# A change to a kernel

A Trainium2 kernel in raw Bass. Each change is traced through the code before it is run; then its result is given, and at the end why.

## The inputs

The reference program's inputs, by name, type and shape:

~~~text
x: float32 [128, 32, 256]
ctx_1024: float32 [128, 257, 256]
L0_xattn_Wq: float32 [256, 256]
L0_xattn_bq: float32 [256]
L0_xattn_Wk: float32 [256, 256]
L0_xattn_bk: float32 [256]
L0_xattn_Wv: float32 [256, 256]
L0_xattn_bv: float32 [256]
L0_xattn_Wo: float32 [256, 256]
L0_xattn_bo: float32 [256]
L0_attn_q_w: float32 [256, 256]
L0_attn_q_b: float32 [256]
L0_attn_k_w: float32 [256, 256]
L0_attn_k_b: float32 [256]
L0_attn_v_w: float32 [256, 256]
L0_attn_v_b: float32 [256]
L0_attn_o_w: float32 [256, 256]
L0_attn_o_b: float32 [256]
L0_attn_qn_scale: float32 [256]
L0_attn_kn_scale: float32 [256]
L0_ffn_gate_w: float32 [256, 8]
L0_ffn_gate_b: float32 [8]
L0_ffn_w1: float32 [8, 256, 1024]
L0_ffn_b1: float32 [8, 1024]
L0_ffn_w2: float32 [8, 1024, 256]
L0_ffn_b2: float32 [8, 256]
~~~

## The kernel

This version passes the check below. Parts that the changes do not touch are left out, as marked.

~~~python
from contextlib import ExitStack
import numpy as np
import concourse.bass as bass
from concourse import mybir
F32 = mybir.dt.float32
F32R = mybir.dt.float32r
BF16 = mybir.dt.bfloat16
I32 = mybir.dt.int32
ALU = mybir.AluOpType
ACT = mybir.ActivationFunctionType
AX = mybir.AxisListType
P = 128
B, L, D = 128, 32, 256
# ... lines 14 to 16 left out
H, HD = 16, 16
C = D // P
TB = P // L
T = B * L // P
HH = H // C
MT = H * L // P
E, CAP, F = 8, 160, 1024
FT = F // P
CR = CAP - P
ROW = 2 * D + 2
# ... lines 27 to 33 left out
NCONST = _at
# ... lines 35 to 58 left out
HI, LO = 0, 1
def floor0(count):
    return max(count, 0) if isinstance(count, int) else count
def build(nc, a, out):
    ctx = ExitStack()
    with ctx:
# ... lines 65 to 70 left out
        slots = nc.dram_tensor("slots", (E * CAP, ROW), F32, kind="Internal").ap()
        wq, wk, wv, wo, av, ao = (sb(n, [P, C, D]) for n in ("wq", "wk", "wv", "wo", "av", "ao"))
        aqk = sb("aqk", [P, C, 2 * D])
        gw = sb("gw", [P, C, E])
        const = sb("const", [P, NCONST])
        wk_p, wv_p, av_p = (sb(n, [P, 2, C, D], F32R) for n in ("wk_p", "wv_p", "av_p"))
        aqk_p = sb("aqk_p", [P, 2, C, 2 * D], F32R)
        k = {n: const[:, lo:hi] for n, (lo, hi) in CONST.items()}
        tri_bf, ones_bf = sb("tri_bf", [P, P], BF16), sb("ones_bf", [P, P], BF16)
        b_q, b_k, b_v = (sb(n, [P, C]) for n in ("b_q", "b_k", "b_v"))
        qn, kn = sb("qn", [P, C]), sb("kn", [P, C])
        r_o, r_v2, r_o2 = (sb(n, [P, D]) for n in ("r_o", "r_v2", "r_o2"))
        r_qk = sb("r_qk", [P, 2 * D])
        r_g = sb("r_g", [P, E])
        ctxT = sb("ctxT", [P, 2, C, 2, S])
        lastT = sb("lastT", [P, C, B])
        ctx_p = sb("ctx_p", [P, 2, 2, C, SM], F32R)
        klast = sb("klast", [P, C, B])
        klast_p = sb("klast_p", [P, 2, C, B], F32R)
        vlast = sb("vlast", [P, T, C, TB])
        kT = sb("kT", [P, 2, 2, C, SE], F32R)
        vv = sb("vv", [P, 2, C, D])
        xq, xn, xnT, qT = sb("xq", [P, D]), sb("xn", [P, D]), sb("xnT", [P, C, P]), sb("qT", [P, C, P])
# ... lines 94 to 105 left out
        qbd2 = sb("qbd2", [P, C, HH, P])
        v2 = sb("v2", [P, D])
        th, tabs, sneg = (sb(n, [P, 2 * D]) for n in ("th", "tabs", "sneg"))
        wbd = sb("wbd", [P, H, P])
        ssum, att2 = sb("ssum", [P, C, P]), sb("att2", [P, C, P])
        row = sb("row", [P, ROW])
# ... lines 112 to 119 left out
        seen = sb("seen", [P, E], BF16)
# ... lines 121 to 124 left out
        w1 = sb("w1", [P, 2, C, F])
        w2 = sb("w2", [P, 2, FT, D])
        b1, b2 = sb("b1", [P, E, FT]), sb("b2", [P, E, C])
        ra, rb = sb("ra", [P, 2, ROW]), sb("rb", [CR, 2, ROW])
        disp = sb("disp", [P, C, CAP])
        hid = sb("hid", [P, FT, CAP])
        eo = sb("eo", [P, C, CAP])
        fa, fb = sb("fa", [P, 2, D]), sb("fb", [CR, 2, D])
        score = ps("score", [P, MT, 512])
        kps, vps = ps("kps", [P, C, SM]), ps("vps", [P, C, D])
        shared = ps("shared", [P, 512])
# ... lines 136 to 142 stand in the diff
            xrb_done o1_ps x1_step x1_done x1_pow y1_done sq_done rms_step rrms_done x1b_done y1t_ps y1T_done
            qk_ps qk_done qkc_done qks_done rope_done v2_ps v2_done qkt_ps qkT_done qbd2_in s2_ps sig_done
            sm_ps sm_step ssum_done pv2_ps ext2_step att2_done o2_ps x2_step x2_done x2_pow y2_done x2_out
            y2t_ps y2T_done g_ps route_step logit_done ex_done oh_done cum_ps pos_step cum_read seen_done pos_done
            slot_step slot_done sent slots_init slots_zero away_done top_done att_tmp
            th_done relu_done sneg_exp
            ra_in0 ra_in1 w1_in0 w1_in1 ffb_in dt_ps dt_evac h_ps hid_done eo_ps eo_done et_ps fin_done fin_out0 fin_out1
            wparts_hi wparts_done klast_hi klast_parts ctx_hi ctx_parts qbd_hi qbd_parts k_lo y1T_hi y1T_parts
# ... lines 151 to 156 left out
        def tiles(*, loop, body):
            for i in range(3):
                body(i)
            with loop(3, T - 1) as i:
                body(i)
            body(T - 1)
            body(T)
            body(T + 1)
        def stages(i):
# ... lines 166 to 186 stand in the diff
                for c in range(C):
                    sp.dma_start(ctxT[:, r, c], a["ctxT"][c * P:(c + 1) * P, bass.ds(b, 2), :]).then_inc(ctx_in[r], 16)
            def load_x(dst, t, done):
                sp.dma_start(dst[:, :], a["x"][bass.ds(P * t, P), :]).then_inc(s[done], 16)
            def send_diag(src, dst, done):
                for h in range(HH):
                    sp.dma_start(dst(h), src(h)).then_inc(s[done], 16)
            def send_queries(t):
                sp.wait_ge(s["qT_done"], t + 1)
                settle(sp)
                sp.wait_ge(s["qbd_parts"], floor0(TB * t))
                settle(sp)
# ... lines 199 to 215 stand in the diff
                if q:
                    load_ctx(i + 1, 1)
# ... lines 218 to 223 stand in the diff
                if s2:
                    sp.wait_ge(s["x2_done"], i - 1)
                    sp.dma_start(out[bass.ds(P * (i - 2), P), :], row[:, D:2 * D]).then_inc(s["x2_out"], 16)
            tiles(loop=sp.Fori, body=body)
            sp.wait_ge(s["sent"], 16 * T)
            def load_rows(e, r):
                sp.dma_start(ra[:, r, :], slots[bass.ds(CAP * e, P), :]).then_inc(s[f"ra_in{r}"], 16)
                sp.dma_start(rb[:, r, :], slots[bass.ds(CAP * e + P, CR), :]).then_inc(s[f"ra_in{r}"], 16)
            def load_expert(e, r):
                sp.dma_start(w1[:, r], a["w1"][bass.ds(e, 1), :, :].rearrange("a (c p) f -> p (a c) f", c=C)
                             ).then_inc(s[f"w1_in{r}"], 16)
                sp.dma_start(w2[:, r], a["w2"][bass.ds(e, 1), :, :].rearrange("a (t p) d -> p (a t) d", t=FT)
                             ).then_inc(s[f"w1_in{r}"], 16)
            for r in range(2):
                load_rows(r, r)
            with sp.Fori(0, E // 2 - 1) as i:
                for r in range(2):
                    sp.wait_ge(s["et_ps"], 2 * i + r + 1)
                    settle(sp)
                    load_expert(2 * i + r + 2, r)
                    sp.wait_ge(s[f"fin_out{r}"], 32 * i + 32)
                    load_rows(2 * i + r + 2, r)
            for r in range(2):
                sp.wait_ge(s[f"fin_out{r}"], 32 * (E // 2))
            sp.wait_ge(s["x2_out"], 16 * T)
# ... lines 249 to 262 stand in the diff
                    last = nc.tensor.transpose(sh_c[:, c], xn[:, c * P:(c + 1) * P], k["ident"])
                last.then_inc(s["qt_ps"], 1)
            def project_queries(t):
                pe.wait_ge(s["xnT_done"], t + 1)
                for c in range(C):
                    for n in range(C):
                        last = mm(sh_c[:, c], wq[:, n, c * P:(c + 1) * P], xnT[:, n, :], start=n == 0, stop=n == C - 1)
                last.then_inc(s["q_ps"], 1)
            def keys(t, j):
                b, g = TB * t + j, j % 2
                pe.wait_ge(s["ctx_parts"], b + 1)
                pe.wait_ge(s["k_lo"], b)
                for c in range(C):
                    for n in range(C):
                        for x, y in PASSES:
                            last = mm(kps[:, c, :], wk_p[:, x, n, c * P:(c + 1) * P], ctx_p[:, g, y, n, :],
                                      start=(n, x) == (0, LO), stop=(n, y) == (C - 1, LO))
                last.then_inc(s["k_done"], 1)
# ... lines 281 to 327 left out
            def last_probs(t):
                pe.wait_ge(s["plast_done"], TB * (t + 1))
                for c in range(C):
                    for g in range(2):
                        last = mm(sh_c[:, c], k["spread"][:, g * P:(g + 1) * P],
                                  plast[:, 2 * c + g, :, :].rearrange("p j q -> p (j q)"), start=g == 0, stop=g == 1)
                last.then_inc(s["ll_ps"], 1)
            def project_out(x, w, ready, t, done):
                pe.wait_ge(s[ready], t + 1)
                for c in range(C):
                    last = mm(shared[:, 0:D], x[:, c, :], w[:, c, :], start=c == 0, stop=c == C - 1)
                last.then_inc(s[done], 1)
            def transpose_rows(x, ready, t, done):
                pe.wait_ge(s[ready], t + 1)
                for c in range(C):
# ... lines 343 to 348 stand in the diff
                        last = mm(shared[:, :], y1T_p[:, x, c, :], aqk_p[:, y, c, :],
                                  start=(c, x) == (0, LO), stop=(c, y) == (C - 1, LO))
                last.then_inc(s["qk_ps"], 1)
            def project_v2(t):
                pe.wait_ge(s["y1T_parts"], t + 1)
                for c in range(C):
                    for x, y in PASSES:
                        last = mm(shared[:, 0:D], y1T_p[:, x, c, :], av_p[:, y, c, :],
                                  start=(c, x) == (0, LO), stop=(c, y) == (C - 1, LO))
# ... lines 358 to 378 left out
            def weighted_values2(t):
                pe.wait_ge(s["v2_done"], t + 1)
                for c in range(C):
                    for g in range(4):
                        last = mm(shared[32 * g:32 * g + 32, c * D:(c + 1) * D], v2[:, c * P + 32 * g:c * P + 32 * g + 32],
                                  wbd[:, 8 * c + 2 * g:8 * c + 2 * g + 2, :].rearrange("p h n -> p (h n)"),
                                  start=True, stop=True)
                last.then_inc(s["pv2_ps"], 1)
            def gate(t):
                pe.wait_ge(s["y2T_done"], t + 1)
                for c in range(C):
                    last = mm(shared[:, 0:E], y2T[:, c, :], gw[:, c, :], start=c == 0, stop=c == C - 1)
                last.then_inc(s["g_ps"], 1)
            def positions(t):
                pe.wait_ge(s["oh_done"], t + 1)
                pe.wait_ge(s["seen_done"], t + 1)
# ... lines 395 to 418 stand in the diff
                    (1, 0): q and (lambda: (turn("qT_done", i + 2), project_queries(i + 1))),
                    (1, 1): s1 and (lambda: (turn("y1T_done", t1 + 1), transpose_rows(y1, "y1_done", t1, "y1t_ps"))),
                    (1, 2): s2 and (lambda: (turn("sm_step", 2 * (t2 + 1)), weight_sums(t2))),
                    (1, 3): s2 and (lambda: (turn("ext2_step", 2 * (t2 + 1)), weighted_values2(t2))),
                    (2, 0): s1 and (lambda: (turn("qk_done", t1 + 1), project_qk(t1))),
                    (2, 2): s2 and (lambda: (turn("x2_step", 3 * t2 + 1), project_out(att2, ao, "att2_done", t2, "o2_ps"))),
                    (2, 3): s1 and (lambda: (turn("qkT_done", t1 + 1), transpose_qk(t1))),
# ... lines 426 to 432 stand in the diff
                        between[j, place]()
                for j in range(TB):
# ... lines 435 to 439 left out
                    if ahead:
                        keys(ta, ja)
# ... lines 442 to 446 left out
                        transpose_probs(i, j)
                    short(j, 3)
# ... lines 449 to 454 stand in the diff
            turn("dt_evac", 0)
            def expert(i, r):
# ... lines 457 to 459 left out
                for c in range(C):
                    nc.tensor.transpose(dps[:, c, 0:P], ra[:, r, c * P:(c + 1) * P], k["ident"])
                    last = nc.tensor.transpose(dps[:, c, P:CAP], rb[:, r, c * P:(c + 1) * P],
# ... lines 463 to 465 left out
                pe.wait_ge(s[f"w1_in{r}"], 32 * (i + 1))
                for f in range(FT):
                    if f % 3 == 0:
                        pe.wait_ge(s["hid_done"], floor0(FT * (e - 1) + min(f + 3, FT)))
# ... lines 470 to 475 left out
                for c in range(C):
                    for f in range(FT):
                        if c == 0:
                            pe.wait_ge(s["hid_done"], FT * e + f + 1)
# ... lines 480 to 485 left out
                for c in range(C):
                    nc.tensor.transpose(kps[:, 0, c * P:(c + 1) * P], eo[:, c, 0:P], k["ident"])
                    last = nc.tensor.transpose(vps[0:CR, 0, c * P:(c + 1) * P], eo[:, c, P:CAP], k["ident"])
# ... lines 489 to 491 left out
            with pe.Fori(1, E // 2) as i:
                expert(i, 0)
                expert(i, 1)
# ... lines 495 to 512 stand in the diff
            def exps(t, j):
                b = TB * t + j
                act.wait_ge(s["plast_done"], b)
                for c in range(C):
                    act.wait_ge(s["max_done"], 2 * b + c + 1)
                    for g in range(2):
                        m = 2 * c + g
                        last = af(prob[:, m, :], score[:, m, 0:S], ACT.Exp, bias=nmx[:, m:m + 1], scale=1.0,
                                  accum_out=esum[:, m:m + 1])
                    last.then_inc(s["exp_done"], 1)
            def keys(t, j):
                b = TB * t + j
                act.wait_ge(s["k_done"], b + 1)
                act.wait_ge(s["s_done"], floor0(2 * (b - 1)))
                for c in range(C):
                    last = af(kT[:, j % 2, HI, c, 0:SM], kps[:, c, :], ACT.Identity, bias=b_k[:, c:c + 1], scale=1.0)
                last.then_inc(s["k_evac"], 1)
            def context_hi(t, j):
# ... lines 531 to 533 left out
                af(ctx_p[:, g, HI, :, :], ctxT[:, r, :, g, 0:SM], ACT.Copy).then_inc(s["ctx_hi"], 1)
# ... lines 535 to 541 left out
            def values(t, j):
# ... lines 543 to 545 left out
                af(vv[:, j % 2], vps[:, :, :], ACT.Copy).then_inc(s["v_evac"], 1)
            def probsT(t, j):
                b = TB * t + j
                act.wait_ge(s["pt_done"], 2 * b + 2)
                af(probT[:, 1, :, :].rearrange("p n x -> p (n x)"), score[:, 2, :], ACT.Copy).then_inc(s["ptb_evac"], 1)
            def squares(t):
                act.wait_ge(s["y1_done"], t + 1)
                act.wait_ge(s["rms_step"], t)
                af(sq[:, :], y1[:, :], ACT.Square, scale=float(1 / np.sqrt(D)), accum_out=msq[:, 0:1]).then_inc(s["sq_done"], 1)
            def sigmoid_tanh(t):
                act.wait_ge(s["s2_ps"], t + 1)
                act.wait_ge(s["sig_done"], TB * t)
                af(th[:, :], shared[:, :], ACT.Tanh, scale=float(SCALE / 2)).then_inc(s["th_done"], 1)
                af(sneg[:, :], shared[:, :], ACT.Relu, scale=-1.0).then_inc(s["relu_done"], 1)
            def sigmoid_exp(t):
                act.wait_ge(s["th_done"], t + 1)
                act.wait_ge(s["relu_done"], t + 1)
                af(tabs[:, :], th[:, :], ACT.Abs)
                af(sneg[:, :], sneg[:, :], ACT.Exp, scale=float(-SCALE)).then_inc(s["sneg_exp"], 1)
            def gate_exp(t):
# ... lines 566 to 583 stand in the diff
                t1, t2 = i - 1, i - 2
# ... lines 585 to 590 stand in the diff
                        exps(i, j)
                    if ahead:
                        keys(ta, ja)
                    if j == 0 and s2:
                        sigmoid_tanh(t2)
                    if j == 1 and s1:
                        squares(t1)
                        copy_rows(y1T[:, :, :], sh_c, "y1t_ps", t1, "y1T_done")
                    if ahead and j < 3:
                        queries_hi(ta, ja)
                    if j == 3 and s2:
                        gate_exp(t2)
# ... lines 603 to 614 left out
                    if j == 2 and s1:
                        act.wait_ge(s["qbd2_in"], 16 * HH * t1)
# ... lines 617 to 619 left out
            act.wait_ge(s["ffb_in"], 32)
            def hidden(e):
                act.wait_ge(s["eo_ps"], e)
                for f in range(FT):
                    if f % 3 == 0:
                        act.wait_ge(s["h_ps"], 3 * e + f // 3 + 1)
                    af(hid[:, f, :], hps[f // 3][:, f % 3, :], ACT.Gelu_apprx_tanh,
                       bias=b1[:, bass.ds(e, 1), f:f + 1].rearrange("p a b -> p (a b)"), scale=1.0).then_inc(s["hid_done"], 1)
            hidden(0)
            with act.Fori(1, E) as e:
                hidden(e)
        @block.vector
        def _(dve):
# ... lines 633 to 654 stand in the diff
                settle(dve)
                v.bn_aggr(mv[n][:, :], stat[n][:, :]).then_inc(s[step], 1)
                dve.wait_ge(s[step], base + 2)
# ... lines 658 to 661 left out
                v.tensor_scalar(ve["q"][:, :], mv["q"][:, 1:2], 1e-5, None, ALU.add).then_inc(s["xn_stat"], 1)
            def norm_x_apply(t):
                dve.wait_ge(s["xn_pow"], t + 1)
# ... lines 665 to 673 stand in the diff
                for c in range(C):
                    last = v.scalar_tensor_tensor(kT[:, j % 2, LO, c, 0:SM], kps[:, c, :], b_k[:, c:c + 1],
                                                  kT[:, j % 2, HI, c, 0:SM].bitcast(F32), ALU.add, ALU.subtract)
                last.then_inc(s["k_lo"], 1)
            def queries(t):
                dve.wait_ge(s["q_ps"], t + 1)
                dve.wait_ge(s["qbd_in"], 16 * HH * t)
                for c in range(C):
                    last = v.tensor_scalar(qT[:, c, :], sh_c[:, c], b_q[:, c:c + 1], None, ALU.add)
# ... lines 683 to 703 left out
            def extract(t):
                dve.wait_ge(s["pv_done"], TB * (t + 1))
                v.tensor_scalar(att[:, :, :], gather[:, :, 0, :], k["even"], None, ALU.mult).then_inc(s["ext_step"], 1)
# ... lines 707 to 709 left out
            def attended(t):
                dve.wait_ge(s["att_tmp"], t + 1)
# ... lines 712 to 716 left out
            def last_values(t):
                dve.wait_ge(s["ll_ps"], t + 1)
                v.tensor_tensor(alast[:, :, :].rearrange("p c (j q) -> p (c j) q", j=TB),
                                shared[:, 0:C * P].rearrange("p (x q) -> p x q", q=L),
                                vlast[:, bass.ds(t, 1), :, :].rearrange("p a c j -> p (a c j)").unsqueeze(2)
                                .to_broadcast([P, C * TB, L]), ALU.mult).then_inc(s["att_tmp"], 1)
            def residual1(t):
# ... lines 724 to 726 left out
                v.tensor_tensor(x1[:, :], shared[:, 0:D], xr[:, :], ALU.add).then_inc(s["x1_step"], 1)
# ... lines 728 to 739 left out
            def evac_qk(t):
                dve.wait_ge(s["qk_ps"], t + 1)
                dve.wait_ge(s["rrms_done"], t + 1)
                v.scalar_tensor_tensor(qk[:, :], shared[:, :], rrms[:, 0:1], r_qk[:, :], ALU.mult, ALU.add
                                       ).then_inc(s["qk_done"], 1)
                dve.wait_ge(s["qk_done"], t + 1)
                v.tensor_tensor(qkc[:, :].rearrange("p (h d) -> p h d", d=HD), qk[:, :].rearrange("p (h d) -> p h d", d=HD),
                                k["cos"].unsqueeze(1).to_broadcast([P, 2 * H, HD]), ALU.mult).then_inc(s["qkc_done"], 1)
            def rope_add(t):
                dve.wait_ge(s["qkc_done"], t + 1)
                dve.wait_ge(s["qks_done"], t + 1)
                v.tensor_tensor(qk[:, :], qkc[:, :], qks[:, :], ALU.add).then_inc(s["rope_done"], 1)
            def evac_v2(t):
# ... lines 753 to 758 stand in the diff
                    v.scalar_tensor_tensor(wbd[b, :, b], tabs[b, :].rearrange("p (h q) -> p h q", h=H), 1.0,
                                           sneg[b, :].rearrange("p (h q) -> p h q", h=H), ALU.add, ALU.mult
                                           ).then_inc(s["sig_done"], 1)
            def sums2(t):
                dve.wait_ge(s["sm_ps"], t + 1)
                v.tensor_scalar(ssum[:, :, :], sh_pair[:, :, 0, :], k["even"], 2e-8, ALU.mult, ALU.add).then_inc(s["sm_step"], 1)
                dve.wait_ge(s["sm_step"], 2 * t + 1)
                v.scalar_tensor_tensor(ssum[:, :, :], sh_pair[:, :, 1, :], k["odd"], ssum[:, :, :], ALU.mult, ALU.add
# ... lines 767 to 770 left out
            def extract2(t):
                dve.wait_ge(s["pv2_ps"], t + 1)
                v.tensor_scalar(att2[:, :, :], sh_pair[:, :, 0, :], k["even"], None, ALU.mult).then_inc(s["ext2_step"], 1)
                dve.wait_ge(s["ext2_step"], 2 * t + 1)
                v.scalar_tensor_tensor(att2[:, :, :], sh_pair[:, :, 1, :], k["odd"], att2[:, :, :], ALU.mult, ALU.add
                                       ).then_inc(s["ext2_step"], 1)
                dve.wait_ge(s["ext2_step"], 2 * t + 2)
                dve.wait_ge(s["ssum_done"], t + 1)
# ... lines 779 to 784 stand in the diff
            def residual2_stats(t):
                dve.wait_ge(s["x2_step"], 3 * t + 1)
                v.bn_stats(stat["2"][:, :], row[:, D:2 * D]).then_inc(s["x2_step"], 1)
# ... lines 788 to 792 left out
            def norm2(t):
                dve.wait_ge(s["x2_pow"], t + 1)
                v.tensor_scalar(row[:, 0:D], row[:, D:2 * D], mv["2"][:, 0:1], rstd["2"][:, 0:1], ALU.subtract, ALU.mult
                                ).then_inc(s["y2_done"], 1)
            def logits(t):
                dve.wait_ge(s["g_ps"], t + 1)
                v.tensor_tensor(logit[:, :], shared[:, 0:E], r_g[:, :], ALU.add).then_inc(s["route_step"], 1)
                dve.wait_ge(s["route_step"], 5 * t + 1)
                v.tensor_reduce(nlm[:, :], logit[:, :], AX.X, ALU.max, negate=True).then_inc(s["logit_done"], 1)
            def choose(t):
                dve.wait_ge(s["ex_done"], t + 1)
                v.reciprocal(rse[:, :], se[:, :]).then_inc(s["route_step"], 1)
                dve.wait_ge(s["route_step"], 5 * t + 2)
                v.tensor_scalar(pr[:, :], ex[:, :], rse[:, 0:1], None, ALU.mult).then_inc(s["route_step"], 1)
                dve.wait_ge(s["route_step"], 5 * t + 3)
                v.tensor_reduce(row[:, 2 * D:2 * D + 1], pr[:, :], AX.X, ALU.max).then_inc(s["route_step"], 1)
                dve.wait_ge(s["route_step"], 5 * t + 4)
                v.scalar_tensor_tensor(eqr[:, :], pr[:, :], row[:, 2 * D:2 * D + 1], k["rank"], ALU.is_equal, ALU.mult
                                       ).then_inc(s["route_step"], 1)
                dve.wait_ge(s["route_step"], 5 * t + 5)
                dve.wait_ge(s["slot_done"], t)
                v.tensor_reduce(top[:, :], eqr[:, :], AX.X, ALU.max).then_inc(s["top_done"], 1)
                dve.wait_ge(s["top_done"], t + 1)
                v.tensor_scalar(oh[:, :], eqr[:, :], top[:, 0:1], None, ALU.is_equal).then_inc(s["oh_done"], 1)
            def position(t):
                dve.wait_ge(s["cum_ps"], t + 1)
                dve.wait_ge(s["oh_done"], t + 1)
                v.tensor_tensor(cumoh[:, :], shared[:, 0:E], oh[:, :], ALU.mult).then_inc(s["cum_read"], 1)
                v.tensor_tensor(seen[:, :], seen[:, :], oh[:, :], ALU.add).then_inc(s["seen_done"], 1)
# ... lines 822 to 836 stand in the diff
                t1, t2 = i - 1, i - 2
                for j in range(TB):
                    if j == 0 and s1:
# ... lines 840 to 845 stand in the diff
                        last_values(t1)
                    if j == 1 and s1:
                        norm1(t1)
                    if j == 1 and q:
                        queries(i + 1)
                    if j == 2 and s1:
                        evac_qk(t1)
                    if xa:
                        normalise(i, j)
                    if j == 0:
                        if s1:
                            attended(t1)
                        if q:
                            norm_x_apply(i + 1)
                    if j == 1 and s2:
# ... lines 861 to 867 stand in the diff
                        residual1(t1)
                    if j == 1 and s2:
                        sums2(t2)
                    if j == 2 and s2:
                        residual2(t2)
                    if j == 2 and s1:
# ... lines 874 to 879 stand in the diff
                        sigmoid_blocks(t2, (0, 1))
                    if j == 1 and s2:
                        inverse2(t2)
                        extract2(t2)
# ... lines 884 to 894 stand in the diff
                e = 2 * i + r
                dve.wait_ge(s["dt_ps"], e + 1)
                v.tensor_copy(disp[:, :, :].rearrange("p c n -> p (c n)"), dps).then_inc(s["dt_evac"], 1)
# ... lines 898 to 903 left out
                v.scalar_tensor_tensor(fa[:, r, :], kps[:, 0, :], ra[:, r, 2 * D:2 * D + 1], ra[:, r, D:2 * D],
                                       ALU.mult, ALU.add)
                v.scalar_tensor_tensor(fb[:, r, :], vps[0:CR, 0, :], rb[:, r, 2 * D:2 * D + 1], rb[:, r, D:2 * D],
                                       ALU.mult, ALU.add).then_inc(s["fin_done"], 1)
            def b2_of(e, c):
                return b2[:, bass.ds(e, 1), c:c + 1].rearrange("p a b -> p (a b)")
            dve.wait_ge(s["ffb_in"], 32)
# ... lines 911 to 916 left out
        def _(pool):
            g = nc.gpsimd
            def power(n, ready, count, t, done):
                pool.wait_ge(s[ready], count)
# ... lines 921 to 925 left out
            def context_lo(t, j):
                b, r, g_ = TB * t + j, j // 2, j % 2
                pool.wait_ge(s["ctx_hi"], b + 1)
                g.tensor_tensor(ctx_p[:, g_, LO, :, :], ctxT[:, r, :, g_, 0:SM], ctx_p[:, g_, HI, :, :].bitcast(F32),
                                ALU.subtract).then_inc(s["ctx_parts"], 1)
            def queries_lo(t, j):
                b = TB * t + j
                pool.wait_ge(s["qbd_hi"], b + 1)
                g.tensor_tensor(qbd_p[:, j % 2, LO, :, :], qbd[:, :, j, :, :].rearrange("p c h q -> p c (h q)"),
                                qbd_p[:, j % 2, HI, :, :].bitcast(F32), ALU.subtract).then_inc(s["qbd_parts"], 1)
            def rows_parts(t):
# ... lines 937 to 939 left out
                g.tensor_copy(y1T_p[:, HI], y1T[:, :, :]).then_inc(s["y1T_hi"], 1)
# ... lines 941 to 943 left out
            def last_prob(t, j):
# ... lines 945 to 948 left out
                g.tensor_tensor(plast[:, :, j, :], k["diag"].unsqueeze(1).to_broadcast([P, MT, L]),
                                prob[:, :, SM:S].to_broadcast([P, MT, L]), ALU.mult).then_inc(s["plast_done"], 1)
            def residual_bias(t):
                pool.wait_ge(s["xr_in"], 16 * (t + 1))
                g.tensor_tensor(xr[:, :], xr[:, :], r_o[:, :], ALU.add).then_inc(s["xrb_done"], 1)
# ... lines 954 to 968 left out
            def residual_bias2(t):
                pool.wait_ge(s["y1_done"], t + 1)
                pool.wait_ge(s["x2_step"], floor0(3 * (t - 1) + 1))
                g.tensor_tensor(x1b[:, :], x1[:, :], r_o2[:, :], ALU.add).then_inc(s["x1b_done"], 1)
            def slot_numbers(t):
# ... lines 974 to 977 left out
                g.tensor_scalar(token[:, :], away[:, :], -float(E * CAP), None, ALU.add).then_inc(s["slot_step"], 1)
# ... lines 979 to 981 left out
                g.tensor_copy(row[:, 2 * D + 1:ROW].bitcast(I32), token[:, :]).then_inc(s["slot_step"], 1)
                g.tensor_tensor(slot[:, :], first[:, :], pos[:, :], ALU.add).then_inc(s["slot_step"], 1)
                pool.wait_ge(s["slot_step"], 7 * t + 4)
                g.tensor_tensor(off[:, :], slot[:, :], away[:, :], ALU.subtract).then_inc(s["slot_step"], 1)
                pool.wait_ge(s["slot_step"], 7 * t + 5)
                settle(pool)
                g.tensor_scalar(kept[:, :], pos[:, :], float(CAP), off[:, 0:1], ALU.is_le, ALU.mult).then_inc(s["slot_step"], 1)
# ... lines 989 to 993 left out
                g.tensor_copy(sloti[:, :], slotf[:, :]).then_inc(s["slot_done"], 1)
                g.tensor_scalar(away[:, :], away[:, :], float(P), None, ALU.add).then_inc(s["away_done"], 1)
# ... lines 996 to 1021 stand in the diff
                for j in range(TB):
                    if xa and (j < TB - 1 or q):
                        last_key(*((i, j + 1) if j < TB - 1 else (i + 1, 0)))
                    if j == 0 and q:
                        power("q", "xn_stat", 3 * (i + 2), i + 1, "xn_pow")
                    if j == 0 and s1:
                        residual_bias(t1)
                    if j == 2 and s1:
                        rope_sin(t1)
                    if xa and j < TB - 1:
                        queries_lo(i, j + 1)
# ... lines 1033 to 1085 left out
~~~

## The check

Each version is built for the chip and then run in the instruction-level simulator with its race detector on. The run must end, and the outputs must be finite and agree with the reference within bounds. A version can fail by a data race, a semaphore race, a deadlock, NaN or inf, wrong values, a read of memory that it has not written, or a refusal by the build. The simulator fills memory that was never written with NaN and refuses most reads of bytes that still belong to an earlier tile.

## Change 1, to the kernel above

~~~diff
--- before.py
+++ after.py
@@ -136,7 +136,7 @@
         gather = ps("gather", [P, C, 2, P])
         sh_c = shared[:, 0:C * P].rearrange("p (c n) -> p c n", c=C)
         sh_pair = shared[:, :].rearrange("p (c g n) -> p c g n", c=C, g=2)
-        names = """const_in weights_in w_done bf_consts scaled zeroed klast_done vlast_done last_ps_free last_ps
+        names = """const_in wq_in wkv_in weights_in bf_consts scaled zeroed klast_done vlast_done last_ps
             xq_in xr_in xn_stat xn_pow xn_done qt_ps xnT_done q_ps qT_done qbd_in
             k_done k_evac klast_cp v_done v_evac s_done max_done exp_done rsum_done norm_done plast_done
             pt_done pta_evac ptb_evac pv_done ll_ps ext_step att_done
@@ -166,21 +166,10 @@
             if not isinstance(i, int):
                 return True, True, True, True
             return i <= T - 2, i <= T - 1, 1 <= i <= T, 2 <= i
+        def once(t, n=0):
+            return isinstance(t, int) and t == n
         @block.sync
         def _(sp):
-            sp.dma_start(const[:, :], a["const"]).then_inc(s["const_in"], 16)
-            for dst, src in ((wk, "Wk"), (wq, "Wq"), (wv, "Wv"), (wo, "Wo"), (av, "v_w"), (ao, "o_w")):
-                sp.dma_start(dst[:], a[src].rearrange("(c p) n -> p c n", c=C)).then_inc(s["weights_in"], 16)
-            sp.dma_start(aqk[:, :, 0:D], a["q_w"].rearrange("(c p) n -> p c n", c=C)).then_inc(s["weights_in"], 16)
-            sp.dma_start(aqk[:, :, D:2 * D], a["k_w"].rearrange("(c p) n -> p c n", c=C)).then_inc(s["weights_in"], 16)
-            sp.dma_start(gw[:], a["gate_w"].rearrange("(c p) n -> p c n", c=C)).then_inc(s["weights_in"], 16)
-            for dst, src in ((b_q, "bq"), (b_k, "bk"), (b_v, "bv"), (qn, "qn"), (kn, "kn")):
-                sp.dma_start(dst[:, :], a[src].rearrange("(c p) -> p c", c=C),
-                             allow_slow_non_contiguous=True).then_inc(s["weights_in"], 16)
-            for dst, src in ((r_o[:, :], "bo"), (r_v2[:, :], "v_b"), (r_o2[:, :], "o_b"),
-                             (r_qk[:, 0:D], "q_b"), (r_qk[:, D:2 * D], "k_b"), (r_g[:, :], "gate_b")):
-                sp.dma_start(dst, a[src].partition_broadcast(P)).then_inc(s["weights_in"], 16)
-            sp.dma_start(lastT[:], a["lastT"].rearrange("(c p) b -> p c b", c=C)).then_inc(s["weights_in"], 16)
             def load_ctx(t, r):
                 sp.wait_ge(s["ctx_parts"], floor0(TB * t + 2 * r - 2))
                 b = TB * t + 2 * r
@@ -199,17 +188,34 @@
                 send_diag(lambda h: qT[HD * h:HD * (h + 1), :, :].rearrange("p c (j q) -> p c j q", j=TB),
                           lambda h: qbd[HD * h:HD * (h + 1), :, :, h, :], "qbd_in")
             load_x(xq, 0, "xq_in")
+            sp.dma_start(const[:, :], a["const"]).then_inc(s["const_in"], 16)
+            sp.dma_start(wq[:], a["Wq"].rearrange("(c p) n -> p c n", c=C)).then_inc(s["wq_in"], 16)
             load_ctx(0, 0)
+            sp.dma_start(b_q[:, :], a["bq"].rearrange("(c p) -> p c", c=C),
+                         allow_slow_non_contiguous=True).then_inc(s["wq_in"], 16)
             load_ctx(0, 1)
+            sp.wait_ge(s["zeroed"], 1)
+            send_queries(0)
+            for dst, src in ((qn, "qn"), (kn, "kn")):
+                sp.dma_start(dst[:, :], a[src].rearrange("(c p) -> p c", c=C),
+                             allow_slow_non_contiguous=True).then_inc(s["weights_in"], 16)
+            for dst, src in ((aqk[:, :, 0:D], "q_w"), (aqk[:, :, D:2 * D], "k_w"), (av[:], "v_w"), (wo[:], "Wo"),
+                             (ao[:], "o_w"), (gw[:], "gate_w")):
+                sp.dma_start(dst, a[src].rearrange("(c p) n -> p c n", c=C)).then_inc(s["weights_in"], 16)
+            for dst, src in ((r_o[:, :], "bo"), (r_v2[:, :], "v_b"), (r_o2[:, :], "o_b"),
+                             (r_qk[:, 0:D], "q_b"), (r_qk[:, D:2 * D], "k_b"), (r_g[:, :], "gate_b")):
+                sp.dma_start(dst, a[src].partition_broadcast(P)).then_inc(s["weights_in"], 16)
             load_x(xr, 0, "xr_in")
-            sp.wait_ge(s["zeroed"], 4)
-            send_queries(0)
             def body(i):
                 q, xa, s1, s2 = stages(i)
                 if q:
                     sp.wait_ge(s["xn_done"], i + 1)
                     load_x(xq, i + 1, "xq_in")
                     load_ctx(i + 1, 0)
+                if once(i, 1):
+                    sp.wait_ge(s["slots_init"], 2)
+                    for n in range(E * CAP // P):
+                        sp.dma_start(slots[n * P:(n + 1) * P, :], row[:, :]).then_inc(s["slots_zero"], 16)
                 if s1 and xa:
                     sp.wait_ge(s["x1_done"], i)
                     load_x(xr, i, "xr_in")
@@ -218,6 +224,8 @@
                 if q:
                     send_queries(i + 1)
                 if s1:
+                    if once(i, 1):
+                        sp.wait_ge(s["zeroed"], 3)
                     sp.wait_ge(s["qkT_done"], i)
                     send_diag(lambda h: qkT[HD * h:HD * (h + 1), 0:C, :],
                               lambda h: qbd2[HD * h:HD * (h + 1), :, h, :], "qbd2_in")
@@ -249,14 +257,14 @@
         @block.tensor
         def _(pe):
             mm = nc.tensor.matmul
-            pe.wait_ge(s["weights_in"], 16 * 21)
-            pe.wait_ge(s["const_in"], 16)
-            for w, o in ((wk, 0), (wv, C * P)):
-                for c in range(C):
-                    for n in range(C):
-                        last = mm(shared[:, o + c * P:o + (c + 1) * P], w[:, n, c * P:(c + 1) * P], lastT[:, n, :],
-                                  start=n == 0, stop=n == C - 1)
-            last.then_inc(s["last_ps"], 1)
+            def last_rows():
+                pe.wait_ge(s["wkv_in"], 16 * 5)
+                for w, o in ((wk, 0), (wv, C * P)):
+                    for c in range(C):
+                        for n in range(C):
+                            last = mm(shared[:, o + c * P:o + (c + 1) * P], w[:, n, c * P:(c + 1) * P], lastT[:, n, :],
+                                      start=n == 0, stop=n == C - 1)
+                last.then_inc(s["last_ps"], 1)
             def transpose_queries(t):
                 pe.wait_ge(s["xn_done"], t + 1)
                 for c in range(C):
@@ -343,6 +351,8 @@
                     last = nc.tensor.transpose(sh_c[:, c], x[:, c * P:(c + 1) * P], k["ident"])
                 last.then_inc(s[done], 1)
             def project_qk(t):
+                if once(t):
+                    pe.wait_ge(s["wparts_done"], 5)
                 pe.wait_ge(s["y1T_parts"], t + 1)
                 for c in range(C):
                     for x, y in PASSES:
@@ -395,24 +405,29 @@
                 pe.wait_ge(s["bf_consts"], 2)
                 mm(shared[:, 0:E], tri_bf[:, :], oh[:, :], start=True, stop=False)
                 mm(shared[:, 0:E], ones_bf[:, :], seen[:, :], start=False, stop=True).then_inc(s["cum_ps"], 1)
-            reader = ["vlast_done", 1]
+            reader = ["const_in", 16]
             def turn(sem_name, count):
                 pe.wait_ge(s[reader[0]], reader[1])
                 reader[:] = sem_name, count
             turn("xnT_done", 1)
             transpose_queries(0)
             turn("qT_done", 1)
+            pe.wait_ge(s["wq_in"], 32)
             project_queries(0)
-            pe.wait_ge(s["wparts_done"], 5)
+            turn("vlast_done", 1)
+            last_rows()
+            pe.wait_ge(s["wparts_done"], 2)
             keys(0, 0)
             values(0, 0)
             def body(i):
                 q, xa, s1, s2 = stages(i)
                 t1, t2 = i - 1, i - 2
                 if not isinstance(i, int):
-                    reader[:] = "cum_read", i - 2
+                    reader[:] = "v2_done", i - 1
+                t3 = (t2 - 1) if not isinstance(i, int) or i >= 3 else None
                 between = {
-                    (0, 0): s1 and (lambda: (turn("att_tmp", t1 + 1), last_probs(t1))),
+                    (0, 0): lambda: (t3 is not None and (turn("cum_read", t3 + 1), positions(t3)),
+                                     s1 and (turn("att_tmp", t1 + 1), last_probs(t1))),
                     (0, 1): s2 and (lambda: (turn("relu_done", t2 + 1), scores2(t2))),
                     (0, 2): s1 and (lambda: (turn("x1_step", 3 * t1 + 1), project_out(att, wo, "att_done", t1, "o1_ps"))),
                     (0, 3): q and (lambda: (turn("xnT_done", i + 2), transpose_queries(i + 1))),
@@ -426,7 +441,6 @@
                     (3, 0): s2 and (lambda: (turn("y2T_done", t2 + 1), transpose_rows(row, "y2_done", t2, "y2t_ps"))),
                     (3, 1): s2 and (lambda: (turn("logit_done", t2 + 1), gate(t2))),
                     (3, 2): s1 and (lambda: (turn("v2_done", t1 + 1), project_v2(t1))),
-                    (3, 3): s2 and (lambda: (turn("cum_read", t2 + 1), positions(t2))),
                 }
                 def short(j, place):
                     if between.get((j, place)):
@@ -449,6 +463,8 @@
                     if xa:
                         weighted_values(i, j)
             tiles(loop=pe.Fori, body=body)
+            turn("cum_read", T)
+            positions(T - 1)
             hps = [score[:, m, 0:3 * CAP].rearrange("p (f n) -> p f n", f=3) for m in range(3)]
             dps = shared[:, 0:C * CAP].rearrange("p (c n) -> p c n", c=C)
             ops_ = score[:, 3, 0:C * CAP].rearrange("p (c n) -> p c n", c=C)
@@ -495,18 +511,19 @@
         @block.scalar
         def _(act):
             af = nc.scalar.activation
-            for r in range(2):
-                act.dma_start(w1[:, r], a["w1"][r, :, :].rearrange("(c p) f -> p c f", c=C)).then_inc(s[f"w1_in{r}"], 16)
-                act.dma_start(w2[:, r], a["w2"][r, :, :].rearrange("(t p) d -> p t d", t=FT)).then_inc(s[f"w1_in{r}"], 16)
-            act.dma_start(b1[:], a["b1"].rearrange("e (t p) -> p e t", t=FT),
-                          allow_slow_non_contiguous=True).then_inc(s["ffb_in"], 16)
-            act.dma_start(b2[:], a["b2"].rearrange("e (c p) -> p e c", c=C),
-                          allow_slow_non_contiguous=True).then_inc(s["ffb_in"], 16)
-            act.wait_ge(s["weights_in"], 16 * 21)
-            act.wait_ge(s["last_ps"], 1)
-            for c in range(C):
-                last = af(klast[:, c, :], shared[:, c * P:(c + 1) * P], ACT.Identity, bias=b_k[:, c:c + 1], scale=1.0)
-            last.then_inc(s["klast_done"], 1)
+            for dst, src in ((wk[:], a["Wk"]), (wv[:], a["Wv"]), (lastT[:], a["lastT"])):
+                act.dma_start(dst, src.rearrange("(c p) n -> p c n", c=C)).then_inc(s["wkv_in"], 16)
+            for dst, src in ((b_k, "bk"), (b_v, "bv")):
+                act.dma_start(dst[:, :], a[src].rearrange("(c p) -> p c", c=C),
+                              allow_slow_non_contiguous=True).then_inc(s["wkv_in"], 16)
+            def load_experts():
+                for r in range(2):
+                    act.dma_start(w1[:, r], a["w1"][r, :, :].rearrange("(c p) f -> p c f", c=C)).then_inc(s[f"w1_in{r}"], 16)
+                    act.dma_start(w2[:, r], a["w2"][r, :, :].rearrange("(t p) d -> p t d", t=FT)).then_inc(s[f"w1_in{r}"], 16)
+                act.dma_start(b1[:], a["b1"].rearrange("e (t p) -> p e t", t=FT),
+                              allow_slow_non_contiguous=True).then_inc(s["ffb_in"], 16)
+                act.dma_start(b2[:], a["b2"].rearrange("e (c p) -> p e c", c=C),
+                              allow_slow_non_contiguous=True).then_inc(s["ffb_in"], 16)
             def copy_rows(dst, src, ready, t, done):
                 act.wait_ge(s[ready], t + 1)
                 af(dst, src, ACT.Copy).then_inc(s[done], 1)
@@ -566,18 +583,22 @@
                 act.wait_ge(s["logit_done"], t + 1)
                 act.wait_ge(s["route_step"], floor0(5 * t))
                 af(ex[:, :], logit[:, :], ACT.Exp, bias=nlm[:, 0:1], scale=1.0, accum_out=se[:, 0:1]).then_inc(s["ex_done"], 1)
-            for part, full in ((wk_p, wk), (wv_p, wv)):
-                af(part[:, HI], full[:, :, :], ACT.Copy).then_inc(s["wparts_hi"], 1)
+            def weight_hi(part, full):
+                af(part, full, ACT.Copy).then_inc(s["wparts_hi"], 1)
+            act.wait_ge(s["wkv_in"], 16 * 5)
+            weight_hi(wk_p[:, HI], wk[:, :, :])
+            copy_rows(xnT[:, :, :], sh_c, "qt_ps", 0, "xnT_done")
+            weight_hi(wv_p[:, HI], wv[:, :, :])
             context_hi(0, 0)
-            copy_rows(xnT[:, :, :], sh_c, "qt_ps", 0, "xnT_done")
+            act.wait_ge(s["last_ps"], 1)
+            for c in range(C):
+                last = af(klast[:, c, :], shared[:, c * P:(c + 1) * P], ACT.Identity, bias=b_k[:, c:c + 1], scale=1.0)
+            last.then_inc(s["klast_done"], 1)
+            act.wait_ge(s["klast_done"], 1)
             af(klast_p[:, HI], klast[:, :, :], ACT.Copy).then_inc(s["klast_hi"], 1)
             context_hi(0, 1)
-            act.wait_ge(s["scaled"], 2 * C)
-            for c in range(C):
-                af(aqk_p[:, HI, c], aqk[:, c, :], ACT.Copy).then_inc(s["wparts_hi"], 1)
-            af(av_p[:, HI], av[:, :, :], ACT.Copy).then_inc(s["wparts_hi"], 1)
+            keys(0, 0)
             queries_hi(0, 0)
-            keys(0, 0)
             values(0, 0)
             def body(i):
                 q, xa, s1, s2 = stages(i)
@@ -585,6 +606,13 @@
                 for j in range(TB):
                     ahead = xa and (j < TB - 1 or q)
                     ta, ja = (i, j + 1) if j < TB - 1 else (i + 1, 0)
+                    if j == 0 and once(i):
+                        load_experts()
+                    if j == 3 and once(i):
+                        act.wait_ge(s["scaled"], 2 * C)
+                        weight_hi(aqk_p[:, HI, 0], aqk[:, 0, :])
+                        weight_hi(aqk_p[:, HI, 1], aqk[:, 1, :])
+                        weight_hi(av_p[:, HI], av[:, :, :])
                     if j == 3 and s2:
                         copy_rows(y2T[:, :, :], sh_c, "y2t_ps", t2, "y2T_done")
                     if xa:
@@ -633,22 +661,28 @@
             v = nc.vector
             v.memset(qbd[:], 0.0).then_inc(s["zeroed"], 1)
             v.memset(kT[:, :, :, :, SM:SE].bitcast(F32), 0.0).then_inc(s["zeroed"], 1)
-            v.memset(qbd2[:], 0.0).then_inc(s["zeroed"], 1)
-            v.memset(wbd[:], 0.0).then_inc(s["zeroed"], 1)
-            v.memset(seen[:, :], 0.0).then_inc(s["seen_done"], 1)
-            v.memset(row[:, :], 0.0).then_inc(s["slots_init"], 1)
-            dve.wait_ge(s["const_in"], 16)
-            v.tensor_copy(tri_bf[:, :], k["tri"]).then_inc(s["bf_consts"], 1)
-            v.tensor_copy(ones_bf[:, :], k["ones"]).then_inc(s["bf_consts"], 1)
-            dve.wait_ge(s["slots_init"], 1)
-            v.tensor_copy(row[:, 2 * D + 1:ROW], k["sentinel"]).then_inc(s["slots_init"], 1)
-            dve.wait_ge(s["weights_in"], 16 * 21)
-            for c in range(C):
-                v.tensor_scalar(aqk[:, c, 0:D], aqk[:, c, 0:D], qn[:, c:c + 1], None, ALU.mult).then_inc(s["scaled"], 1)
-                v.tensor_scalar(aqk[:, c, D:2 * D], aqk[:, c, D:2 * D], kn[:, c:c + 1], None, ALU.mult).then_inc(s["scaled"], 1)
-            dve.wait_ge(s["klast_done"], 1)
-            v.tensor_copy(vlast[:, :, :, :].rearrange("p t c j -> p c t j"),
-                          shared[:, C * P:2 * C * P].rearrange("p (c t j) -> p c t j", c=C, j=TB)).then_inc(s["vlast_done"], 1)
+            def setup(j):
+                if j == 0:
+                    v.memset(qbd2[:], 0.0).then_inc(s["zeroed"], 1)
+                    v.memset(wbd[:], 0.0).then_inc(s["zeroed"], 1)
+                if j == 1:
+                    v.memset(seen[:, :], 0.0).then_inc(s["seen_done"], 1)
+                    v.memset(row[:, :], 0.0).then_inc(s["slots_init"], 1)
+                    v.tensor_copy(tri_bf[:, :], k["tri"]).then_inc(s["bf_consts"], 1)
+                    v.tensor_copy(ones_bf[:, :], k["ones"]).then_inc(s["bf_consts"], 1)
+                    dve.wait_ge(s["slots_init"], 1)
+                    v.tensor_copy(row[:, 2 * D + 1:ROW], k["sentinel"]).then_inc(s["slots_init"], 1)
+                if j == 2:
+                    dve.wait_ge(s["weights_in"], 16 * 14)
+                    for c in range(C):
+                        v.tensor_scalar(aqk[:, c, 0:D], aqk[:, c, 0:D], qn[:, c:c + 1], None, ALU.mult
+                                        ).then_inc(s["scaled"], 1)
+                        v.tensor_scalar(aqk[:, c, D:2 * D], aqk[:, c, D:2 * D], kn[:, c:c + 1], None, ALU.mult
+                                        ).then_inc(s["scaled"], 1)
+                if j == 3:
+                    for c in range(C):
+                        weight_lo(aqk_p[:, LO, c], aqk[:, c, :], aqk_p[:, HI, c], 3 + c)
+                    weight_lo(av_p[:, LO], av[:, :, :], av_p[:, HI], 5)
             def norm_stats(x, n, step, base):
                 v.bn_stats(stat[n][:, :], x).then_inc(s[step], 1)
                 dve.wait_ge(s[step], base + 1)
@@ -665,9 +699,9 @@
                 dve.wait_ge(s["qt_ps"], t)
                 v.tensor_scalar(xn[:, :], xq[:, :], mv["q"][:, 0:1], rstd["q"][:, 0:1], ALU.subtract, ALU.mult
                                 ).then_inc(s["xn_done"], 1)
-            def weight_lo(part, full, count):
+            def weight_lo(lo, full, hi, count):
                 dve.wait_ge(s["wparts_hi"], count)
-                v.tensor_tensor(part[:, LO], full[:], part[:, HI].bitcast(F32), ALU.subtract).then_inc(s["wparts_done"], 1)
+                v.tensor_tensor(lo, full, hi.bitcast(F32), ALU.subtract).then_inc(s["wparts_done"], 1)
             def keys_lo(t, j):
                 b = TB * t + j
                 dve.wait_ge(s["k_evac"], b + 1)
@@ -753,6 +787,8 @@
                 dve.wait_ge(s["v2_ps"], t + 1)
                 v.tensor_tensor(v2[:, :], shared[:, 0:D], r_v2[:, :], ALU.add).then_inc(s["v2_done"], 1)
             def sigmoid_blocks(t, batches):
+                if once(t):
+                    dve.wait_ge(s["zeroed"], 4)
                 dve.wait_ge(s["sneg_exp"], t + 1)
                 for j in batches:
                     b = slice(32 * j, 32 * j + 32)
@@ -779,6 +815,8 @@
                 v.tensor_tensor(att2[:, :, :], att2[:, :, :], ssum[:, :, :], ALU.mult).then_inc(s["att2_done"], 1)
             def residual2(t):
                 dve.wait_ge(s["o2_ps"], t + 1)
+                if once(t):
+                    dve.wait_ge(s["slots_zero"], 16 * (E * CAP // P))
                 dve.wait_ge(s["sent"], 16 * t)
                 dve.wait_ge(s["x2_out"], 16 * t)
                 v.tensor_tensor(row[:, D:2 * D], shared[:, 0:D], x1b[:, :], ALU.add).then_inc(s["x2_step"], 1)
@@ -822,15 +860,15 @@
                 dve.wait_ge(s["cum_read"], t + 1)
                 v.tensor_reduce(pos[:, :], cumoh[:, :], AX.X, ALU.add).then_inc(s["pos_done"], 1)
             norm_x(0)
-            weight_lo(wk_p, wk, 1)
-            weight_lo(wv_p, wv, 2)
             norm_x_apply(0)
-            for c in range(C):
-                dve.wait_ge(s["wparts_hi"], 3 + c)
-                v.tensor_tensor(aqk_p[:, LO, c], aqk[:, c, :], aqk_p[:, HI, c].bitcast(F32), ALU.subtract
-                                ).then_inc(s["wparts_done"], 1)
+            weight_lo(wk_p[:, LO], wk[:, :, :], wk_p[:, HI], 1)
+            dve.wait_ge(s["wq_in"], 32)
             queries(0)
-            weight_lo(av_p, av, 5)
+            weight_lo(wv_p[:, LO], wv[:, :, :], wv_p[:, HI], 2)
+            dve.wait_ge(s["klast_done"], 1)
+            v.tensor_copy(vlast[:, :, :, :].rearrange("p t c j -> p c t j"),
+                          shared[:, C * P:2 * C * P].rearrange("p (c t j) -> p c t j", c=C, j=TB)).then_inc(s["vlast_done"], 1)
+            dve.wait_ge(s["wkv_in"], 16 * 5)
             keys_lo(0, 0)
             def body(i):
                 q, xa, s1, s2 = stages(i)
@@ -840,6 +878,8 @@
                         extract(t1)
                     if xa:
                         maxima(i, j)
+                    if j == 0 and (not isinstance(i, int) or i >= 3):
+                        position(t2 - 1)
                     if j == 0 and q:
                         norm_x(i + 1)
                     if j == 0 and s1:
@@ -861,7 +901,6 @@
                         sigmoid_blocks(t2, (2, 3))
                     if j == 3 and s2:
                         logits(t2)
-                        choose(t2)
                     if xa and (j < TB - 1 or q):
                         keys_lo(*((i, j + 1) if j < TB - 1 else (i + 1, 0)))
                     if j == 0 and s1:
@@ -874,6 +913,10 @@
                         rope_add(t1)
                     if xa:
                         probsT(i, j)
+                    if j == 3 and s1:
+                        evac_v2(t1)
+                    if j == 3 and s2:
+                        choose(t2)
                     if j == 0 and s1:
                         residual1_stats(t1)
                     if j == 0 and s2:
@@ -884,11 +927,10 @@
                     if j == 2 and s2:
                         residual2_stats(t2)
                         norm2(t2)
-                    if j == 3 and s1:
-                        evac_v2(t1)
-                    if j == 3 and s2:
-                        position(t2)
+                    if once(i):
+                        setup(j)
             tiles(loop=dve.Fori, body=body)
+            position(T - 1)
             dps = shared[:, 0:C * CAP]
             ops_ = score[:, 3, 0:C * CAP].rearrange("p (c n) -> p c n", c=C)
             def expert(i, r):
@@ -996,26 +1038,24 @@
                 pool.wait_ge(s["slot_done"], t + 1)
                 pool.wait_ge(s["away_done"], t + 2)
             def send(t):
+                if once(t):
+                    pool.wait_ge(s["slots_zero"], 16 * (E * CAP // P))
                 pool.wait_ge(s["y2_done"], t + 1)
                 settle(pool)
                 g.indirect_dma_start(out=slots, out_offset=bass.IndirectOffsetOnAxis(sloti[:, 0:1], 0), in_=row[:, :],
                                      in_offset=None, bounds_check=E * CAP - 1, oob_is_err=False).then_inc(s["sent"], 16)
             pool.wait_ge(s["const_in"], 16)
             g.tensor_copy(away[:, :], k["token"]).then_inc(s["away_done"], 1)
-            pool.wait_ge(s["slots_init"], 2)
-            for n in range(E * CAP // P):
-                pool.dma_start(slots[n * P:(n + 1) * P, :], row[:, :]).then_inc(s["slots_zero"], 16)
             power("q", "xn_stat", 3, 0, "xn_pow")
             context_lo(0, 0)
             pool.wait_ge(s["klast_hi"], 1)
             g.tensor_tensor(klast_p[:, LO], klast[:, :, :], klast_p[:, HI].bitcast(F32), ALU.subtract
                             ).then_inc(s["klast_parts"], 1)
             context_lo(0, 1)
-            queries_lo(0, 0)
-            pool.wait_ge(s["zeroed"], 4)
+            pool.wait_ge(s["zeroed"], 2)
             pool.wait_ge(s["klast_parts"], 1)
             last_key(0, 0)
-            pool.wait_ge(s["slots_zero"], 16 * (E * CAP // P))
+            queries_lo(0, 0)
             def body(i):
                 q, xa, s1, s2 = stages(i)
                 t1, t2 = i - 1, i - 2
~~~

### Trace

1. Inventory, in diff order.
- Names: `wq_in`, `wkv_in` replace `w_done`, `last_ps_free`. `once(t, n)` is new.
- SP: the first load block is gone. x, const, Wq and bq come first, then `send_queries(0)` after `zeroed` 1, then the other weights. Body 1 zero-fills `slots` and waits `zeroed` 3.
- PE: `last_rows` becomes a function called after `project_queries(0)`. `project_qk(0)` waits `wparts_done` 5. `positions` moves from (3, 3) to (0, 0) of the next body, with a tail call.
- ACT: loads Wk, Wv, lastT, bk, bv. Expert loads move to body 0, j = 0; high parts of aqk and av to body 0, j = 3.
- DVE: `setup(j)` spreads memsets, constants, scaling and low parts over body 0. `position` moves to the next body, and `evac_v2` and `choose` are reordered.
- Pool: the slots fill leaves, its wait moves to `send(0)`, `zeroed` is waited to 2, and `queries_lo(0, 0)` follows `last_key(0, 0)`.

2. DMA counts. `weights_in` gets 2 + 6 + 6 = 14 increments of 16, and DVE waits `16 * 14`. `wkv_in` gets 3 + 2 = 5, waited as `16 * 5`. `wq_in` gets 2, waited as 32. The slots fill is 1280 / 128 = 10 DMAs, waited as 160. Every wait takes the full total, which the Trainium skill's DMA page demands, since partial values say nothing about which bytes landed.

3. Prologue, by hand. PE waits `const_in` 16, then `xn_done` 1, and transposes into `shared`. ACT has `wk_p` HI, then copies to `xnT`. PE's second `turn` waits `xnT_done` 1, then `wq_in` 32, and projects. DVE `queries(0)` gives `qT_done` 1. PE's third `turn` waits that, and `last_rows()` overwrites `shared`. ACT computes `klast` after `last_ps` 1, DVE copies `vlast` after `klast_done`, and the reader is now `vlast_done` 1. The two readers of the bank are ordered by `klast_done`, and PE's next writer, (0, 3) of body 0, waits `vlast_done`.

4. Can the prologue block? PE `keys(0, 0)` needs `wparts_done` 2 and `ctx_parts` 1. DVE gives the second `wparts_done` before its `klast_done` wait. Pool gives `context_lo(0, 0)` before its `klast_hi` wait. ACT reaches `keys(0, 0)` after work that needs only `last_ps`. SP's `send_queries(0)` needs `qT_done` 1 and `qbd_parts` 0. No cycle appears.

5. Who still orders reads of `const` on DVE, whose wait is gone? `setup(1)` reads `k["tri"]`. DVE has by then passed `q_ps` 1 in `queries(0)`, and PE increments that after `const_in` 16. Closed through PE.

6. Other lost waits on `weights_in`. `r_o` is read by Pool in `residual_bias(0)`, body 1, and its printed wait is only `xr_in`. DVE waits `weights_in` 224 in `setup(2)` of body 0, and everything DVE signals in j = 3 follows. Pool's `last_prob` of b = 3 consumes DVE's normalised prob within body 0 as far as its operands show; its waits are left out. `wo` is read after `att_done` 1, from DVE in body 1. `b_v` is covered by DVE's `wkv_in` wait, and `b_q` by `wq_in`.

7. Split weights. ACT in body 0, j = 3 waits `scaled` 2 * C = 4, which DVE gives at the end of j = 2, without needing ACT's j = 3. `wparts_hi` runs 1, 2, 3, 4, 5. DVE waits 3, 4 and 5 in `setup(3)`, and `wparts_done` ends at 5. `project_qk(0)` in body 1 waits that. `project_v2` follows on the same engine. The scaled aqk read back by DVE passes through `wparts_hi`, after ACT's wait on `scaled`.

8. `once` under `tiles`: bodies 0, 1, 2 are called with Python integers, so t1 = 0 in body 1 and t2 = 0 in body 2. All of the `once` waits are emitted. `zeroed` 3 covers `qbd2`, 4 covers `wbd`, and all four memsets are on one engine.

9. `row` and `slots`. SP reads `row` in body 1 after `slots_init` 2. DVE first overwrites it in `residual2(0)` after 160. Pool's token write to `row[:, 2 * D + 1:ROW]` comes in `slot_numbers(0)`, before `send`'s new wait. Its waits at lines 974 to 977 are left out; any on `top_done` or `pos_done` lies behind `residual2(0)` on DVE, so it would be ordered. The scatter itself waits 160.

10. The moved `positions`, first trip. Body 2 ends with reader `v2_done` 2. Body 3 (0, 0) waits it, sets `cum_read` 1 and runs `positions(0)` with `oh_done` 1 and `seen_done` 1. The following turn waits `cum_read` 1, then runs `last_probs(2)`. DVE does `position(0)` after `maxima(3, 0)` and before `last_values`. Within the loop the reader is set to `v2_done`, i - 1, which equals t1 + 1 of the previous body. Last trip: body 33 runs `positions(30)`, its s1 places are off, the reader ends at `logit_done` 32, and the tail runs `positions(31)`, with DVE `position(T - 1)` before the experts.

11. Could PE wait on `cum_read` while DVE waits in `maxima(i, 0)` for scores that PE has not issued? That holds only if `short(0, 0)` precedes the scores. Lines 435 to 439 are left out. They have room for the scores before the first place, and nothing printed shows the bad order.

12. Could Pool block in `slot_numbers(t2)` before work DVE needs? `position(t2)` is now in the next body behind `maxima(i + 1, 0)`, which needs `queries_lo(i + 1, 0)`. Pool's placement is in lines 1033 to 1085, left out, so that cycle is not shown. `choose(t)` waits `slot_done` t, which Pool gives in `slot_numbers(t - 1)` behind `position(t - 1)` at j = 0 of the same body, so the printed part has no cycle.

13. `oh`, `top` and `seen`: `choose(t + 1)` writes `oh` after `position(t)` on DVE, itself after `cum_ps`, so PE has finished reading. `evac_v2` now precedes `choose`, and the following writer of `shared` waits `v2_done`. One bank, one user at a time.

14. The riskiest new access is `positions` writing `shared` at (0, 0), closed by the `v2_done` turn before it and the `cum_read` turn after it. The remaining doubt is a deadlock through Pool's or PE's unprinted order. The forecast is a pass.

Verdict before the run: it passes the check (chance of passing: 77 in 100).

### Result

The version passed the check.

## Why change 1 passed

A near version deadlocked:

~~~text
DeadlockException: Deadlock detected!
simulate(): machine quiescent with 38 timeline(s) still parked — deadlock:
  Core 0: DVE waits for PE, PE waits for DVE.
  The program has branches, so an instruction said to be still to come may never run.
  Core 0: DVE is stuck at I-4350 (EventSemaphore, just before kernel.py:860): cum_ps (Sem181) is 30 and must be >= 31. PE I-2345 (Matmult, kernel.py:407) would add 1, but comes 29 instr
~~~

From that version to this one:

~~~diff
--- before.py
+++ after.py
@@ -427,6 +427,6 @@
                 t3 = (t2 - 1) if not isinstance(i, int) or i >= 3 else None
                 between = {
-                    (0, 0): s1 and (lambda: (t3 is not None and (turn("cum_read", t3 + 1), positions(t3)),
-                                             turn("att_tmp", t1 + 1), last_probs(t1))),
+                    (0, 0): lambda: (t3 is not None and (turn("cum_read", t3 + 1), positions(t3)),
+                                     s1 and (turn("att_tmp", t1 + 1), last_probs(t1))),
                     (0, 1): s2 and (lambda: (turn("relu_done", t2 + 1), scores2(t2))),
                     (0, 2): s1 and (lambda: (turn("x1_step", 3 * t1 + 1), project_out(att, wo, "att_done", t1, "o1_ps"))),
@@ -464,6 +464,4 @@
                         weighted_values(i, j)
             tiles(loop=pe.Fori, body=body)
-            turn("cum_read", T - 1)
-            positions(T - 2)
             turn("cum_read", T)
             positions(T - 1)
@@ -933,5 +931,4 @@
                         setup(j)
             tiles(loop=dve.Fori, body=body)
-            position(T - 2)
             position(T - 1)
             dps = shared[:, 0:C * CAP]
~~~

The easiest place to break is the last body, `body(T + 1)`, i = 33. There `stages` gives s1 false (33 > T = 32) and s2 true. DVE's test is only `i >= 3`, so DVE runs `position(t2 - 1)` = `position(30)` at j = 0, and that waits `cum_ps` ≥ 31. PE must therefore issue `positions(30)` before anything in that body that needs later DVE work. The line that ensures it is the unconditional `(0, 0): lambda:`, with only the `att_tmp` turn and `last_probs` guarded by s1.

The near version put `s1 and` around the whole entry, so PE skipped `positions(30)` in body 33 and left it to `positions(T - 2)` after `tiles`. Bodies 3 to 32 had issued `positions(0)` to `positions(29)`, which is the message's "cum_ps (Sem181) is 30 and must be >= 31". Before the tail PE needs DVE: the turn at (1, 3) waits `sm_step` 64, given by `sums2(31)`, which follows `position(30)` on DVE. Of PE's own wait the message, as printed, says only "PE waits for DVE"; this exact wait, or an unprinted one in `weight_sums`, is likely.

The rule comes from the code and the message: each engine's waits block everything later on it, so the moved producer must be issued before any wait of its engine on work behind the consumer, the drain included; `positions` at (0, 0) of the body in which DVE runs `position` does that here.

The trace in hindsight. The forecast was right. Step 10 decided it: it runs body 33, finds `positions(30)` issued with "its s1 places are off", and pairs the tail with `position(T - 1)`. It does not spell out that DVE's `position(30)` blocks in that same body, so the danger was touched rather than tested.

Step 4 is false in "work that needs only `last_ps`": before `keys(0, 0)` ACT also waits `wkv_in` 80, `qt_ps` 1 and `klast_done` 1, besides unprinted waits in `context_hi`. Its conclusion, no cycle, stands.

Steps 6, 9, 11 and 12 rested on left-out lines. The pass settles, for the simulator, the doubts about `r_o`, the token write to `row`, the place of the scores before (0, 0), and Pool's order. On a chip: not run.

To carry over. When a producer and its consumer on two engines move to a later pipeline stage, compare their guards in the drain bodies, and check that the producer is issued before any of its engine's waits on work that follows the consumer.
